# A change to a kernel

A Trainium2 kernel in raw Bass. Each change is traced through the code before it is run; then its result is given, and at the end why.

## The reference

~~~python
import numpy as np
import jax
import jax.numpy as jnp
def _softmax(x, axis=-1):
    return jax.nn.softmax(x, axis=axis)
def _gelu(x):
    return jax.nn.gelu(x, approximate=True)
def _silu(x):
    return jax.nn.silu(x)
def _sigmoid(x):
    return jax.nn.sigmoid(x)
def _layernorm(x, axis=-1, eps=1e-05):
    m = jnp.mean(x, axis=axis, keepdims=True)
    v = jnp.var(x, axis=axis, keepdims=True)
    return (x - m) / jnp.sqrt(v + eps)
def _scatter_add(tgt, idx, src, axis=0):
    return tgt.at[idx].add(src)
def _segment_sum(src, seg, n):
    return jax.ops.segment_sum(src, seg, n)
kernel_name = 'mk_macaron_d1_jaxref_r4_c47bcc'
def setup_inputs(seed: int=0):
    np.random.seed(seed)
    _w = jnp.asarray
    def _L0_attn_setup():
        import jax, jax.numpy as jnp
        import numpy as np
        BATCH, L, DM, N, R = (2, 512, 256, 16, 64)
        DT_MIN, DT_MAX = (0.001, 0.1)
        key = jax.random.key(seed)
        ks = jax.random.split(key, 6)
        x = jax.random.normal(ks[0], (BATCH, L, DM), jnp.float32)
        W_in = jax.random.normal(ks[1], (DM, 2 * N), jnp.float32) / np.sqrt(DM)
        b_in = jnp.zeros((2 * N,), jnp.float32)
        W_dt1 = jax.random.normal(ks[2], (DM, R), jnp.float32) / np.sqrt(DM)
        b_dt1 = jnp.zeros((R,), jnp.float32)
        dt_std = R ** (-0.5)
        W_dt2 = jax.random.uniform(ks[3], (R, DM), jnp.float32, minval=-dt_std, maxval=dt_std)
        u = jax.random.uniform(ks[4], (DM,), jnp.float32)
        dt0 = jnp.exp(u * (np.log(DT_MAX) - np.log(DT_MIN)) + np.log(DT_MIN))
        b_dt2 = dt0 + jnp.log(-jnp.expm1(-dt0))
        A_row = -(1.0 + jnp.arange(N, dtype=jnp.float32))
        A = jnp.tile(A_row[None, None, None, :], (1, 1, DM, 1))
        D = jnp.ones((DM,), jnp.float32)
        return {'x': x, 'W_in': W_in, 'b_in': b_in, 'W_dt1': W_dt1, 'b_dt1': b_dt1, 'W_dt2': W_dt2, 'b_dt2': b_dt2, 'A': A, 'D': D}
    _L0_attn_in = _L0_attn_setup()
    def _L0_ffn_setup():
        import jax, jax.numpy as jnp
        import numpy as np
        BLOCK_SIZE = 32
        FP6_E2M3_MAX = 7.5
        def _build_fp6_e2m3_grid():
            vals = set()
            for bits in range(64):
                s = bits >> 5 & 1
                e = bits >> 3 & 3
                m = bits & 7
                v = m / 8.0 if e == 0 else (1.0 + m / 8.0) * 2.0 ** (e - 1)
                vals.add(-v if s else v)
            return np.array(sorted(vals), dtype=np.float32)
        _GRID = jnp.asarray(_build_fp6_e2m3_grid())
        def _nearest_on_grid(x, grid):
            idx = jnp.clip(jnp.searchsorted(grid, x), 0, grid.shape[0] - 1)
            idx_lo = jnp.maximum(idx - 1, 0)
            v_hi = grid[idx]
            v_lo = grid[idx_lo]
            return jnp.where(jnp.abs(x - v_lo) <= jnp.abs(x - v_hi), v_lo, v_hi)
        def _mx_quantize(t, eps=1e-30):
            rows, K = t.shape
            blocks = t.reshape(rows, K // BLOCK_SIZE, BLOCK_SIZE)
            scales = jnp.maximum(jnp.max(jnp.abs(blocks), axis=-1) / FP6_E2M3_MAX, eps)
            q = _nearest_on_grid(blocks / scales[..., None], _GRID)
            return (q, scales)
        key = jax.random.key(seed)
        k1, k2, k3 = jax.random.split(key, 3)
        x = jax.random.normal(k1, (8, 2048, 256), dtype=jnp.float32)
        weight = jax.random.normal(k2, (256, 256), dtype=jnp.float32) * 0.02
        bias = jax.random.normal(k3, (256,), dtype=jnp.float32) * 0.02
        return {'x': x, 'weight': weight, 'bias': bias}
    _L0_ffn_in = _L0_ffn_setup()
    _d = {'L0_attn_x': _L0_attn_in['x'], 'L0_attn_W_in': _L0_attn_in['W_in'], 'L0_attn_b_in': _L0_attn_in['b_in'], 'L0_attn_W_dt1': _L0_attn_in['W_dt1'], 'L0_attn_b_dt1': _L0_attn_in['b_dt1'], 'L0_attn_W_dt2': _L0_attn_in['W_dt2'], 'L0_attn_b_dt2': _L0_attn_in['b_dt2'], 'L0_attn_A': _L0_attn_in['A'], 'L0_attn_D': _L0_attn_in['D'], 'L0_ffn_weight': _L0_ffn_in['weight'], 'L0_ffn_bias': _L0_ffn_in['bias']}
    _x0 = _d['L0_attn_x']
    _d['L0_attn_x'] = jax.random.normal(jax.random.fold_in(jax.random.key(seed), 1), (16, 512, 256), dtype=_x0.dtype)
    del _x0
    return _d
def reference(L0_attn_x, L0_attn_W_in, L0_attn_b_in, L0_attn_W_dt1, L0_attn_b_dt1, L0_attn_W_dt2, L0_attn_b_dt2, L0_attn_A, L0_attn_D, L0_ffn_weight, L0_ffn_bias):
    def _L0_attn_ref(x, W_in, b_in, W_dt1, b_dt1, W_dt2, b_dt2, A, D):
        import jax, jax.numpy as jnp
        import numpy as np
        BATCH, L, DM, N, R = (2, 512, 256, 16, 64)
        DT_MIN, DT_MAX = (0.001, 0.1)
        BC = x @ W_in + b_in
        Bm, Cm = (BC[..., :N], BC[..., N:])
        dt = jax.nn.softplus((x @ W_dt1 + b_dt1) @ W_dt2 + b_dt2)
        dt = jnp.clip(dt, 1e-07, 1000000.0)
        tmp = A * dt[..., None]
        A_bar = jnp.exp(tmp)
        B_barX = jnp.expm1(tmp) / tmp * dt[..., None] * Bm[:, :, None, :] * x[..., None]
        def combine(e1, e2):
            a1, b1 = e1
            a2, b2 = e2
            return (a1 * a2, a2 * b1 + b2)
        _, h = jax.lax.associative_scan(combine, (A_bar, B_barX), axis=1)
        return jnp.sum(h * Cm[:, :, None, :], axis=-1) + D * x
    def _L0_ffn_ref(x, weight, bias):
        import jax, jax.numpy as jnp
        import numpy as np
        BLOCK_SIZE = 32
        FP6_E2M3_MAX = 7.5
        def _build_fp6_e2m3_grid():
            vals = set()
            for bits in range(64):
                s = bits >> 5 & 1
                e = bits >> 3 & 3
                m = bits & 7
                v = m / 8.0 if e == 0 else (1.0 + m / 8.0) * 2.0 ** (e - 1)
                vals.add(-v if s else v)
            return np.array(sorted(vals), dtype=np.float32)
        _GRID = jnp.asarray(_build_fp6_e2m3_grid())
        def _nearest_on_grid(x, grid):
            idx = jnp.clip(jnp.searchsorted(grid, x), 0, grid.shape[0] - 1)
            idx_lo = jnp.maximum(idx - 1, 0)
            v_hi = grid[idx]
            v_lo = grid[idx_lo]
            return jnp.where(jnp.abs(x - v_lo) <= jnp.abs(x - v_hi), v_lo, v_hi)
        def _mx_quantize(t, eps=1e-30):
            rows, K = t.shape
            blocks = t.reshape(rows, K // BLOCK_SIZE, BLOCK_SIZE)
            scales = jnp.maximum(jnp.max(jnp.abs(blocks), axis=-1) / FP6_E2M3_MAX, eps)
            q = _nearest_on_grid(blocks / scales[..., None], _GRID)
            return (q, scales)
        batch_shape = x.shape[:-1]
        in_features = x.shape[-1]
        x2 = x.astype(jnp.float32).reshape(-1, in_features)
        w2 = weight.astype(jnp.float32)
        xq, xs = _mx_quantize(x2)
        wq, ws = _mx_quantize(w2)
        xd = (xq * xs[..., None]).reshape(x2.shape)
        wd = (wq * ws[..., None]).reshape(w2.shape)
        out = xd @ wd.T + bias
        return out.reshape(*batch_shape, -1)
    x = L0_attn_x
    x = x + 0.5 * _L0_ffn_ref(_layernorm(x, axis=-1), L0_ffn_weight, L0_ffn_bias)
    x = x + _L0_attn_ref(_layernorm(x, axis=-1), L0_attn_W_in, L0_attn_b_in, L0_attn_W_dt1, L0_attn_b_dt1, L0_attn_W_dt2, L0_attn_b_dt2, L0_attn_A, L0_attn_D)
    x = x + 0.5 * _L0_ffn_ref(_layernorm(x, axis=-1), L0_ffn_weight, L0_ffn_bias)
    return x
_drawn_inputs = setup_inputs
def setup_inputs(seed=0):
    import zlib
    import numpy as np
    out = dict(_drawn_inputs(seed))
    spreads = {'L0_attn_b_in': (0.0, 0.725), 'L0_attn_b_dt1': (0.0, 0.8), 'L0_attn_D': (1.0, 0.2)}
    factors = {'L0_ffn_bias': 3.801}
    for name, (base, spread) in spreads.items():
        noise = np.random.default_rng([zlib.crc32(name.encode()), seed]).standard_normal(out[name].shape)
        drawn = base * np.exp(spread * noise) if base else spread * noise
        out[name] = jnp.asarray(drawn.astype(out[name].dtype))
    for name, factor in factors.items():
        out[name] = (out[name] * factor).astype(out[name].dtype)
    return out
~~~

## The kernel

This version passes the check below. Parts that the changes do not touch are left out, as marked.

~~~python
import concourse.bass as bass
from concourse import mybir
from contextlib import ExitStack
BATCHES, SEQ, DM, NSTATE, RANK = 16, 512, 256, 16, 64
P = 128
TILES = SEQ // P
HALVES = DM // P
BLOCK = 32
BLOCKS = TILES * DM // BLOCK
CH = RANK + NSTATE
EPS = 1e-5
DEPTH = 4
LAG = 2
C_GROUP = 4
FP6_MAX = 7.5
CODE = 64.0
PRE_USES = ["f1_transpose0", "f1_transpose1", "f1_product0", "f1_product1",
            "z_transpose0", "z_transpose1", "project_ch", "project_b", "dt0", "dt1"]
POST_USES = ["y_transpose0", "y_transpose1", "f2_transpose0", "f2_transpose1", "f2_product0", "f2_product1"]
ALL_USES = POST_USES[0:2] + PRE_USES + POST_USES[2:6]
PROLOGUE, FIRST, MIDDLE, LAST, EPILOGUE = range(5)
def scratch_use(phase, b, use):
    if phase == PROLOGUE:
        start, at = 0, PRE_USES.index(use)
    elif phase == FIRST:
        start, at = len(PRE_USES), PRE_USES.index(use)
    else:
        start = 2 * len(PRE_USES) - len(ALL_USES) + b * len(ALL_USES)
        at = ALL_USES.index(use) if phase == MIDDLE else POST_USES.index(use)
        if phase == EPILOGUE:
            start += len(POST_USES)
    return at % 2, start // 2 + at // 2 if isinstance(start, int) else \
        b * (len(ALL_USES) // 2) + (len(PRE_USES) - len(ALL_USES) // 2 + at // 2)
def macaron_kernel(nc, x, W_in, b_in, W_dt1, b_dt1, W_dt2, b_dt2, A, D, W_ffn, b_ffn, out):
    f32, bf16, fp8 = mybir.dt.float32, mybir.dt.bfloat16, mybir.dt.float8e4
    ALU, ACT, AX = mybir.AluOpType, mybir.ActivationFunctionType, mybir.AxisListType
    with ExitStack() as ctx:
        def sb(name, shape, dt=f32):
            return ctx.enter_context(nc.sbuf_tensor(name, shape, dt))
        def bank(name):
            return ctx.enter_context(nc.psum_tensor(name, [P, 512], f32))
        def sem(name):
            return ctx.enter_context(nc.semaphore(name))
# ... lines 44 to 67 left out
        x_in = sb("x_in", [P, 2, TILES, DM])
        x_biased = sb("x_biased", [P, TILES, DM])
        x1 = sb("x1", [P, 2, TILES, DM])
        z = sb("z", [P, 2, TILES, DM])
        x2 = sb("x2", [P, TILES, DM])
# ... lines 73 to 96 left out
        norm1, norm_mix, norm2 = Norm("n1"), Norm("nm"), Norm("n2")
        quant1, quant2 = Quant("f1"), Quant("f2")
# ... lines 99 to 114 left out
        x_loaded = [sem("x_loaded0"), sem("x_loaded1")]
# ... lines 116 to 140 left out
        N_WEIGHTS = 16 * 14
        SETUP_BIAS = 1
        SETUP_W_SCALE = SETUP_BIAS + 3
        SETUP_W_CODE = SETUP_W_SCALE + 1
        SETUP_W_DEQ = SETUP_W_CODE + 1
        SETUP_DONE = SETUP_W_DEQ + 3
        c_rows = nc.dram_tensor("c_rows", (2, NSTATE, SEQ), f32, kind="Internal").ap()
        x_rows = x.rearrange("b (j p) c -> b p j c", p=P)
        out_rows = out.rearrange("b (j p) c -> b p j c", p=P)
        def turn(b, per, k):
            return b * per + k
        def loads_before(b, par):
            return b * 8 + (16 + 8 * par)
        def wait(engine, semaphore, value):
            if not isinstance(value, int) or value > 0:
                engine.wait_ge(semaphore, value)
        def cols(j):
            return slice(j * P, (j + 1) * P)
        def halfrows(t, h):
            return t[:, 2 * h:2 * h + 2, :]
        def spread_blocks(t, n):
            return t.unsqueeze(2).broadcast_to([P, n, BLOCK])
        def drive_program(engine, batch, slot_ahead, prepare, finish):
            prepare(0, 0)
            slot_ahead(0, 0, 0)
            batch(0, 0, FIRST)
            with engine.Fori(0, (BATCHES - 2) // 2) as i:
                batch(2 * i + 1, 1, MIDDLE)
                batch(2 * i + 2, 0, MIDDLE)
            batch(BATCHES - 1, 1, LAST)
            finish(BATCHES - 1, 1)
        block = ctx.enter_context(nc.Block())
        @block.sync
        def _(sp):
            for dst, src in [
                (w_rows[:, :, :], W_ffn.rearrange("(a p) k -> p a k", p=P)),
                (w_ch[:, :, 0:RANK], W_dt1.rearrange("(a p) n -> p a n", p=P)),
                (w_ch[:, :, RANK:CH], W_in[:, NSTATE:2 * NSTATE].rearrange("(a p) n -> p a n", p=P)),
# ... lines 179 to 188 left out
                (bias_raw[:, :], b_ffn.partition_broadcast(P)),
            ]:
                sp.dma_start(dst, src).then_inc(weights_in, 16)
            def load(c, par):
                sp.dma_start(x_in[:, par], x_rows[c]).then_inc(x_loaded[par], 16)
            def spread_c(b, par, g):
                if g:
                    wait(sp, products, turn(b, NSTATE, (g - 1) * C_GROUP))
                sp.dma_start(c_sb[:, g % 2], c_rows[par, g * C_GROUP:(g + 1) * C_GROUP, :]
                             .partition_broadcast(P)).then_inc(c_spread[g % 2], 16)
            def batch(b, par, phase):
                if phase != LAST:
                    load(b + 1, 1 - par)
                sp.wait_ge(abs_done, turn(b, 2, 1))
                wait(sp, products, turn(b, NSTATE, -C_GROUP))
                sp.dma_start(c_rows[par], ch_sb[RANK:CH, par, :]).then_inc(c_kept, 16)
                sp.wait_ge(c_kept, turn(b, 16, 16))
                for g in range(NSTATE // C_GROUP):
                    spread_c(b, par, g)
            load(0, 0)
            batch(0, 0, FIRST)
            with sp.Fori(0, (BATCHES - 2) // 2) as i:
                batch(2 * i + 1, 1, MIDDLE)
                batch(2 * i + 2, 0, MIDDLE)
            batch(BATCHES - 1, 1, LAST)
        @block.gpsimd
        def _(pool):
            nc.gpsimd.memset(ident[:, :], 0.0).then_inc(ident_done, 1)
# ... lines 217 to 220 left out
            nc.gpsimd.affine_select(out=ident[:, :], in_=ident[:, :], compare_op=ALU.not_equal, fill=1.0,
                                    base=0, pattern=[[-1, P]], channel_multiplier=1).then_inc(ident_done, 1)
            def newton(c, norm):
                v, y, t = norm.moments[:, :, 1], norm.root[:, 1, :], norm.newton
                pool.wait_ge(norm.root_done, turn(c, 2, 2))
# ... lines 226 to 235 left out
                nc.gpsimd.tensor_tensor(norm.rstd[:, :], t[:, 4], y, ALU.mult).then_inc(norm.rstd_steps, 1)
            def dequantise(c, q):
                pool.wait_ge(q.coded, turn(c, 1, 1))
                nc.gpsimd.tensor_tensor(pool_gate[:, :], eps[:, 0:1], eps[:, 0:1], ALU.add)
                nc.gpsimd.tensor_tensor(
                    q.rows[:, :, :].rearrange("p j (k e) -> p (j k) e", e=BLOCK),
                    q.code[:, :].rearrange("p (k e) -> p k e", e=BLOCK),
                    spread_blocks(q.scale[:, 1, :], BLOCKS), ALU.mult).then_inc(q.dequantised, 1)
            def bias_x(c, par, loads):
                pool.wait_ge(x_loaded[par], loads)
                wait(pool, norm_mix.stats_done, turn(c, 4, 0))
                nc.gpsimd.tensor_tensor(x_biased[:, :, :], x_in[:, par], bias_half[:, :].unsqueeze(1)
                                        .broadcast_to([P, TILES, DM]), ALU.add).then_inc(x_biased_done, 1)
            def bias_x2(c):
                pool.wait_ge(norm2.stats_done, turn(c, 4, 4))
                nc.gpsimd.tensor_tensor(x2_biased[:, :, :], x2[:, :, :], bias_half[:, :].unsqueeze(1)
                                        .broadcast_to([P, TILES, DM]), ALU.add).then_inc(x2_biased_done, 1)
            def softplus_sum(c, steps):
                if 0 in steps:
                    pool.wait_ge(round_done, turn(c, 1, 1))
                    nc.gpsimd.tensor_tensor(sp_sum[:, :, :], sp_exp[:, :, :], sp_sum[:, :, :],
                                            ALU.subtract).then_inc(soft_steps, 1)
                if 1 in steps:
                    pool.wait_ge(soft_steps, turn(c, 3, 1))
                    pool.wait_ge(ln_done, turn(c, 2, 2))
                    nc.gpsimd.tensor_tensor(sp_sum[:, :, :], sp_sum[:, :, :], sp_ln[:, :, :],
                                            ALU.add).then_inc(soft_steps, 1)
                if 2 in steps:
                    pool.wait_ge(soft_steps, turn(c, 3, 2))
                    nc.gpsimd.tensor_tensor(sp_sum[:, :, :], sp_sum[:, :, :], sp_relu[:, :, :],
                                            ALU.add).then_inc(soft_steps, 1)
# ... lines 267 to 271 left out
                nc.gpsimd.tensor_tensor(state[:, i], state[:, i], c_sb[:, g % 2, n % C_GROUP].unsqueeze(1)
                                        .broadcast_to([P, HALVES, SEQ]), ALU.mult).then_inc(products, 1)
            def batch(b, par, phase):
                pre, post = phase in (FIRST, MIDDLE), phase in (MIDDLE, LAST)
                for n in range(NSTATE):
                    product(b, n)
                    if pre and n == 0:
                        newton(b + 1, norm1)
                    if pre and n == 1:
                        bias_x(b + 1, 1 - par, loads_before(b, par))
                    if pre and n == 2:
                        dequantise(b + 1, quant1)
                    if post and n == 5:
                        newton(b - 1, norm2)
                    if pre and n == 6:
                        newton(b + 1, norm_mix)
                    if post and n == 8:
                        bias_x2(b - 1)
                    if post and n == 10:
                        dequantise(b - 1, quant2)
                    if pre and n in (12, 13):
                        softplus_sum(b + 1, (0,) if n == 12 else (1, 2))
            def prepare(c, par):
                pool.wait_ge(setup_dve, SETUP_BIAS)
                bias_x(c, par, 16)
                newton(c, norm1)
                dequantise(c, quant1)
                newton(c, norm_mix)
                softplus_sum(c, (0, 1, 2))
            def finish(c, par):
                bias_x2(c)
                newton(c, norm2)
                dequantise(c, quant2)
            drive_program(pool, batch, lambda b, par, n: None, prepare, finish)
        @block.scalar
        def _(act):
# ... lines 308 to 311 left out
            for h in range(HALVES):
                nc.scalar.activation(w_ffnT[:, h, :], scratch[0][:, h * DM:(h + 1) * DM], ACT.Copy,
                                     scale=0.5).then_inc(setup_act, 1)
            def root(c, norm):
                act.wait_ge(norm.moments_done, turn(c, 4, 4))
                nc.scalar.activation(norm.root[:, 0, :], norm.moments[:, :, 1], ACT.Ln,
                                     bias=eps[:, 0:1]).then_inc(norm.root_done, 1)
                act.wait_ge(norm.root_done, turn(c, 2, 1))
                nc.scalar.activation(norm.root[:, 1, :], norm.root[:, 0, :], ACT.Exp,
                                     scale=-0.5).then_inc(norm.root_done, 1)
            def drain(phase, b, use, dst):
                k, before = scratch_use(phase, b, use)
                act.wait_ge(scratch_filled[k], before + 1)
                nc.scalar.activation(dst, scratch[k][:, :], ACT.Copy).then_inc(scratch_drained[k], 1)
            def drain_ch(phase, b, par):
                k, before = scratch_use(phase, b, "project_ch")
                act.wait_ge(scratch_filled[k], before + 1)
                nc.scalar.activation(ch_sb[:, par], scratch[k][0:CH, :], ACT.Identity,
                                     bias=b_ch[:, 0:1]).then_inc(scratch_drained[k], 1)
# ... lines 331 to 341 left out
            def slot(b, par, n):
                i = n % DEPTH
                if n == 0:
                    act.wait_ge(norm_mix.normed, turn(b, 4, 4))
                wait(act, bz_transposed, turn(b, NSTATE, n + 1 - DEPTH))
                for j in range(TILES):
# ... lines 348 to 355 left out
            def store(phase, b, c, par):
# ... lines 357 to 359 left out
                act.dma_start(out_rows[c], x3[:, par]).then_inc(x3_free[par], 16)
            def copy_y(c):
                act.wait_ge(reduced, turn(c, NSTATE, NSTATE))
                for h in range(HALVES):
                    nc.scalar.activation(y_sb[:, h], y_acc[h][:, :], ACT.Copy).then_inc(y_copied, 1)
            def batch(b, par, phase):
                pre, post = phase in (FIRST, MIDDLE), phase in (MIDDLE, LAST)
                for n in range(NSTATE):
                    if n < NSTATE - 2:
                        slot(b, par, n + 2)
                    if pre and n == 0:
                        root(b + 1, norm1)
                    if post and n == 1:
                        copy_y(b - 1)
                    if pre and n == 4:
                        drain(phase, b, "f1_transpose0", quant1.deqT[:, 0])
                        drain(phase, b, "f1_transpose1", quant1.deqT[:, 1])
                    if post and n == 5:
                        root(b - 1, norm2)
                    if pre and n == 6:
                        root(b + 1, norm_mix)
                    if pre and n == 8:
                        drain(phase, b, "z_transpose0", zT[:, 1 - par, 0])
                        drain(phase, b, "z_transpose1", zT[:, 1 - par, 1])
                    if pre and n == 9:
                        drain_ch(phase, b, 1 - par)
                    if pre and n == 10:
                        softplus(phase, b, b + 1, 0)
                        softplus(phase, b, b + 1, 1)
                    if post and n == 12:
                        drain(phase, b, "f2_transpose0", quant2.deqT[:, 0])
                        drain(phase, b, "f2_transpose1", quant2.deqT[:, 1])
                if pre:
                    first_slots(b + 1, 1 - par)
                if post:
                    store(phase, b, b - 1, 1 - par)
# ... lines 396 to 398 left out
            def prepare(c, par):
                root(c, norm1)
                drain(PROLOGUE, c, "f1_transpose0", quant1.deqT[:, 0])
                drain(PROLOGUE, c, "f1_transpose1", quant1.deqT[:, 1])
                root(c, norm_mix)
                drain(PROLOGUE, c, "z_transpose0", zT[:, par, 0])
                drain(PROLOGUE, c, "z_transpose1", zT[:, par, 1])
                drain_ch(PROLOGUE, c, par)
                softplus(PROLOGUE, c, c, 0)
                softplus(PROLOGUE, c, c, 1)
            def finish(c, par):
                copy_y(c)
                root(c, norm2)
                drain(EPILOGUE, c, "f2_transpose0", quant2.deqT[:, 0])
                drain(EPILOGUE, c, "f2_transpose1", quant2.deqT[:, 1])
                store(EPILOGUE, c, c, par)
                for k in range(2):
                    act.wait_ge(x3_free[k], 16 + 16 * BATCHES // 2)
            drive_program(act, batch, lambda b, par, n: first_slots(b, par), prepare, finish)
        @block.vector
        def _(dve):
            def link(instruction, count):
                instruction.then_inc(setup_dve, 1)
                dve.wait_ge(setup_dve, count)
            def gate(semaphore, value):
                dve.wait_ge(semaphore, value)
                nc.vector.memset(dve_gate[:, :], 0.0)
            def scales(rows, scale, blocks, semaphore, base):
                nc.vector.tensor_reduce(scale[:, 0, :], rows.rearrange("p j (k e) -> p (j k) e", e=BLOCK), AX.X,
                                        ALU.max, apply_absolute_value=True).then_inc(semaphore, 1)
                dve.wait_ge(semaphore, base + 1)
                nc.vector.tensor_scalar(scale[:, 1, :], scale[:, 0, :], CODE / FP6_MAX, CODE * 1e-30,
                                        ALU.mult, ALU.max).then_inc(semaphore, 1)
                dve.wait_ge(semaphore, base + 2)
                nc.vector.reciprocal(scale[:, 2, :], scale[:, 1, :]).then_inc(semaphore, 1)
                gate(semaphore, base + 3)
# ... lines 435 to 455 left out
            def moments(c, rows, norm):
                for j in range(TILES):
                    nc.vector.bn_stats(norm.stats[:, j, :], rows[:, j, :]).then_inc(norm.stats_done, 1)
                gate(norm.stats_done, turn(c, 4, 4))
                for j in range(TILES):
                    nc.vector.bn_aggr(norm.moments[:, j, :], norm.stats[:, j, :]).then_inc(norm.moments_done, 1)
            def normalise(c, dst, rows, norm):
                dve.wait_ge(norm.rstd_steps, turn(c, 6, 6))
                for j in range(TILES):
                    nc.vector.tensor_scalar(dst[:, j, :], rows[:, j, :], norm.moments[:, j, 0:1],
                                            norm.rstd[:, j:j + 1], ALU.subtract, ALU.mult).then_inc(norm.normed, 1)
            def quantise_scales(c, q, norm):
                dve.wait_ge(norm.normed, turn(c, 4, 4))
                scales(q.rows[:, :, :], q.scale, BLOCKS, q.scale_steps, turn(c, 3, 0))
            def quantise_codes(q):
                encode(q.rows[:, :, :], q.code[:, :], q.scale, BLOCKS).then_inc(q.coded, 1)
# ... lines 472 to 480 left out
            def add_ffn1(phase, b, c, par):
                dve.wait_ge(x_biased_done, turn(c, 1, 1))
                for h in range(2):
                    drain_sum(phase, b, f"f1_product{h}", halfrows(x1[:, par], h), halfrows(x_biased, h))
                summed(phase, b, "f1_product")
            def add_mixer(phase, b, c, par):
                for h in range(2):
                    drain_sum(phase, b, f"y_transpose{h}", halfrows(x2, h), halfrows(x1[:, par], h))
                summed(phase, b, "y_transpose")
            def add_ffn2(phase, b, c, par, stores):
                dve.wait_ge(x2_biased_done, turn(c, 1, 1))
                dve.wait_ge(x3_free[par], stores)
                for h in range(2):
                    drain_sum(phase, b, f"f2_product{h}", halfrows(x3[:, par], h), halfrows(x2_biased, h))
            def take_b(phase, b, c, par):
                k, before = scratch_use(phase, b, "project_b")
                dve.wait_ge(scratch_filled[k], before + 1)
                nc.vector.tensor_tensor(b_rows[:, par], scratch[k][:, 0:TILES * NSTATE]
                                        .rearrange("p (j n) -> p j n", j=TILES),
                                        b_b[:, :].unsqueeze(1).broadcast_to([P, TILES, NSTATE]),
                                        ALU.add).then_inc(scratch_drained[k], 1)
            def softplus_round(c):
                dve.wait_ge(exp_done, turn(c, 2, 2))
                nc.vector.tensor_scalar(sp_sum[:, :, :], sp_exp[:, :, :], 1.0, -1.0, ALU.add,
                                        ALU.add).then_inc(round_done, 1)
            def clip_dt(c, par):
                dve.wait_ge(soft_steps, turn(c, 3, 3))
                nc.vector.tensor_scalar(dt_sb[:, par], sp_sum[:, :, :], 1e-7, 1e6, ALU.max, ALU.min).then_inc(dt_ready, 1)
            def slot(b, n):
                i, k = n % 2, n % DEPTH
                dve.wait_ge(bz_transposed, turn(b, NSTATE, n + 1))
                for h in range(HALVES):
                    dve.wait_ge(decay_ready, turn(b, 2 * NSTATE, 2 * n + h + 1))
                    nc.vector.scalar_tensor_tensor(drive[i][h][:, :], decay[:, k, h], -1.0, drive[i][h][:, :],
                                                   ALU.add, ALU.mult).then_inc(drive_ready, 1)
                wait(dve, reduced, turn(b, NSTATE, n + 1 - DEPTH))
                for h in range(HALVES):
                    dve.wait_ge(drive_ready, turn(b, 2 * NSTATE, 2 * n + h + 1))
                    nc.vector.tensor_tensor_scan(state[:, k, h], decay[:, k, h], drive[i][h][:, :], 0.0,
                                                 ALU.mult, ALU.add).then_inc(scanned, 1)
            def batch(b, par, phase):
                pre, post = phase in (FIRST, MIDDLE), phase in (MIDDLE, LAST)
                for n in range(NSTATE):
                    slot(b, n)
                    if pre and n == 0:
                        dve.wait_ge(x_loaded[1 - par], loads_before(b, par))
                        moments(b + 1, x_in[:, 1 - par], norm1)
                    if pre and n == 1:
                        normalise(b + 1, quant1.rows, x_in[:, 1 - par], norm1)
                        quantise_scales(b + 1, quant1, norm1)
                    if pre and n == 2:
                        quantise_codes(quant1)
                    if post and n == 4:
                        add_mixer(phase, b, b - 1, 1 - par)
                    if post and n == 5:
                        moments(b - 1, x2, norm2)
                    if pre and n == 6:
                        add_ffn1(phase, b, b + 1, 1 - par)
                        moments(b + 1, x1[:, 1 - par], norm_mix)
                    if pre and n == 7:
                        normalise(b + 1, z[:, 1 - par], x1[:, 1 - par], norm_mix)
                    if post and n == 8:
                        normalise(b - 1, quant2.rows, x2, norm2)
                    if post and n == 9:
                        quantise_scales(b - 1, quant2, norm2)
                    if post and n == 10:
                        quantise_codes(quant2)
                    if pre and n == 10:
                        take_b(phase, b, b + 1, 1 - par)
                    if pre and n == 12:
                        softplus_round(b + 1)
                    if pre and n == 14:
                        clip_dt(b + 1, 1 - par)
                    if post and n == 15:
                        add_ffn2(phase, b, b - 1, 1 - par, turn(b, 8, 8 * par))
            def prepare(c, par):
                dve.wait_ge(x_loaded[par], 16)
                moments(c, x_in[:, par], norm1)
                normalise(c, quant1.rows, x_in[:, par], norm1)
                quantise_scales(c, quant1, norm1)
                quantise_codes(quant1)
                add_ffn1(PROLOGUE, c, c, par)
                moments(c, x1[:, par], norm_mix)
                normalise(c, z[:, par], x1[:, par], norm_mix)
                take_b(PROLOGUE, c, c, par)
                softplus_round(c)
                clip_dt(c, par)
            def finish(c, par):
                add_mixer(EPILOGUE, c, c, par)
                moments(c, x2, norm2)
                normalise(c, quant2.rows, x2, norm2)
                quantise_scales(c, quant2, norm2)
                quantise_codes(quant2)
                add_ffn2(EPILOGUE, c, c, par, 16 + 8 * (c - par))
            drive_program(dve, batch, lambda b, par, n: None, prepare, finish)
        @block.tensor
        def _(pe):
# ... lines 578 to 583 left out
            pe.wait_ge(setup_act, HALVES)
            def take(phase, b, use):
                k, before = scratch_use(phase, b, use)
                wait(pe, scratch_drained[k], before)
                return k
            def after(phase, b, use):
                k, before = scratch_use(phase, b, use)
                pe.wait_ge(scratch_drained[k], before + 1)
            def transposes(phase, b, use, sources):
                k = take(phase, b, use)
                for j, source in enumerate(sources):
                    last = nc.tensor.transpose(scratch[k][:, cols(j)], source, ident[:, :])
                last.then_inc(scratch_filled[k], 1)
            def ffn_transposes(phase, b, c, which, q):
                pe.wait_ge(q.dequantised, turn(c, 1, 1))
                for h in range(HALVES):
                    transposes(phase, b, f"{which}_transpose{h}", [q.rows[:, j, cols(h)] for j in range(TILES)])
            def ffn_products(phase, b, which, q):
                for h in range(HALVES):
                    after(phase, b, f"{which}_transpose{h}")
                for pair in range(2):
                    k = take(phase, b, f"{which}_product{pair}")
                    for j in range(2):
                        for h in range(HALVES):
                            last = nc.tensor.matmul(scratch[k][:, j * DM:(j + 1) * DM], q.deqT[:, h, cols(2 * pair + j)],
                                                    w_ffnT[:, h, :], start=h == 0, stop=h == HALVES - 1)
                    last.then_inc(scratch_filled[k], 1)
            def z_transposes(phase, b, c, par):
                pe.wait_ge(norm_mix.normed, turn(c, 4, 4))
                for h in range(HALVES):
                    transposes(phase, b, f"z_transpose{h}", [z[:, par, j, cols(h)] for j in range(TILES)])
# ... lines 615 to 639 left out
            def slot(b, par, n):
                i, r = n % 2, n % DEPTH
                pe.wait_ge(bz_ready, turn(b, TILES * NSTATE, TILES * (n + 1)))
                wait(pe, scanned, turn(b, 2 * NSTATE, 2 * n - 2))
                for h in range(HALVES):
                    for j in range(TILES):
                        last = nc.tensor.transpose(drive[i][h][:, cols(j)], bz_rows[:, r, j, cols(h)], ident[:, :])
                last.then_inc(bz_transposed, 1)
# ... lines 648 to 656 left out
                                            start=False, stop=n == NSTATE - 1)
                last.then_inc(reduced, 1)
            def batch(b, par, phase):
                pre, post = phase in (FIRST, MIDDLE), phase in (MIDDLE, LAST)
                for n in range(NSTATE):
                    if n < NSTATE - 1:
                        slot(b, par, n + 1)
                    if n >= LAG:
                        reduce(b, par, n - LAG)
                    elif post:
                        reduce(b - 1, 1 - par, NSTATE - LAG + n)
                    if post and n == 3:
                        y_transposes(phase, b, b - 1)
                    if pre and n == 4:
                        ffn_transposes(phase, b, b + 1, "f1", quant1)
                    if pre and n == 5:
                        ffn_products(phase, b, "f1", quant1)
                    if pre and n == 8:
                        z_transposes(phase, b, b + 1, 1 - par)
                    if pre and n == 9:
                        project(phase, b, 1 - par)
                    if pre and n == 10:
                        project_dt(phase, b, 1 - par)
                    if post and n == 12:
                        ffn_transposes(phase, b, b - 1, "f2", quant2)
                    if post and n == 13:
                        ffn_products(phase, b, "f2", quant2)
                if pre:
                    slot(b + 1, 1 - par, 0)
            def prepare(c, par):
                ffn_transposes(PROLOGUE, c, c, "f1", quant1)
                ffn_products(PROLOGUE, c, "f1", quant1)
                z_transposes(PROLOGUE, c, c, par)
                project(PROLOGUE, c, par)
                project_dt(PROLOGUE, c, par)
            def finish(c, par):
                for n in range(NSTATE - LAG, NSTATE):
                    reduce(c, par, n)
                y_transposes(EPILOGUE, c, c)
                ffn_transposes(EPILOGUE, c, c, "f2", quant2)
                ffn_products(EPILOGUE, c, "f2", quant2)
            drive_program(pe, batch, slot, prepare, finish)
INPUTS = ["x", "W_in", "b_in", "W_dt1", "b_dt1", "W_dt2", "b_dt2", "A", "D", "weight", "bias"]
def kernel(**inputs):
# ... lines 701 to 705 left out
    for name in INPUTS:
# ... lines 707 to 709 left out
        args.append(nc.dram_tensor(name, a.shape, mybir.dt.from_np(a.dtype), kind="ExternalInput").ap())
    out = nc.dram_tensor("out", (BATCHES, SEQ, DM), mybir.dt.float32, kind="ExternalOutput").ap()
# ... lines 712 to 715 left out
~~~

## The check

Each version is built for the chip and then run in the instruction-level simulator with its race detector on. The run must end, and the outputs must be finite and agree with the reference within bounds. A version can fail by a data race, a semaphore race, a deadlock, NaN or inf, wrong values, a read of memory that it has not written, or a refusal by the build. The simulator fills memory that was never written with NaN and refuses most reads of bytes that still belong to an earlier tile.

## Change 1, to the kernel above

~~~diff
--- before.py
+++ after.py
@@ -17,8 +17,8 @@
 PRE_USES = ["f1_transpose0", "f1_transpose1", "f1_product0", "f1_product1",
             "z_transpose0", "z_transpose1", "project_ch", "project_b", "dt0", "dt1"]
 POST_USES = ["y_transpose0", "y_transpose1", "f2_transpose0", "f2_transpose1", "f2_product0", "f2_product1"]
-ALL_USES = POST_USES[0:2] + PRE_USES + POST_USES[2:6]
-PROLOGUE, FIRST, MIDDLE, LAST, EPILOGUE = range(5)
+ALL_USES = PRE_USES[0:4] + POST_USES[0:2] + PRE_USES[4:10] + POST_USES[2:6]
+PROLOGUE, FIRST, MIDDLE, BEFORE_LAST, LAST, EPILOGUE = range(6)
 def scratch_use(phase, b, use):
     if phase == PROLOGUE:
         start, at = 0, PRE_USES.index(use)
@@ -26,7 +26,7 @@
         start, at = len(PRE_USES), PRE_USES.index(use)
     else:
         start = 2 * len(PRE_USES) - len(ALL_USES) + b * len(ALL_USES)
-        at = ALL_USES.index(use) if phase == MIDDLE else POST_USES.index(use)
+        at = ALL_USES.index(use) if phase in (MIDDLE, BEFORE_LAST) else POST_USES.index(use)
         if phase == EPILOGUE:
             start += len(POST_USES)
     return at % 2, start // 2 + at // 2 if isinstance(start, int) else \
@@ -149,8 +149,8 @@
         out_rows = out.rearrange("b (j p) c -> b p j c", p=P)
         def turn(b, per, k):
             return b * per + k
-        def loads_before(b, par):
-            return b * 8 + (16 + 8 * par)
+        def loads_ahead(b, par):
+            return b * 8 + (32 - 8 * par)
         def wait(engine, semaphore, value):
             if not isinstance(value, int) or value > 0:
                 engine.wait_ge(semaphore, value)
@@ -160,18 +160,26 @@
             return t[:, 2 * h:2 * h + 2, :]
         def spread_blocks(t, n):
             return t.unsqueeze(2).broadcast_to([P, n, BLOCK])
+        def steps(phase):
+            return (phase in (FIRST, MIDDLE, BEFORE_LAST), phase in (MIDDLE, BEFORE_LAST, LAST),
+                    phase in (FIRST, MIDDLE))
         def drive_program(engine, batch, slot_ahead, prepare, finish):
             prepare(0, 0)
             slot_ahead(0, 0, 0)
             batch(0, 0, FIRST)
-            with engine.Fori(0, (BATCHES - 2) // 2) as i:
+            with engine.Fori(0, (BATCHES - 4) // 2) as i:
                 batch(2 * i + 1, 1, MIDDLE)
                 batch(2 * i + 2, 0, MIDDLE)
+            batch(BATCHES - 3, 1, MIDDLE)
+            batch(BATCHES - 2, 0, BEFORE_LAST)
             batch(BATCHES - 1, 1, LAST)
             finish(BATCHES - 1, 1)
         block = ctx.enter_context(nc.Block())
         @block.sync
         def _(sp):
+            def load(c, par):
+                sp.dma_start(x_in[:, par], x_rows[c]).then_inc(x_loaded[par], 16)
+            load(0, 0)
             for dst, src in [
                 (w_rows[:, :, :], W_ffn.rearrange("(a p) k -> p a k", p=P)),
                 (w_ch[:, :, 0:RANK], W_dt1.rearrange("(a p) n -> p a n", p=P)),
@@ -189,27 +197,27 @@
                 (bias_raw[:, :], b_ffn.partition_broadcast(P)),
             ]:
                 sp.dma_start(dst, src).then_inc(weights_in, 16)
-            def load(c, par):
-                sp.dma_start(x_in[:, par], x_rows[c]).then_inc(x_loaded[par], 16)
             def spread_c(b, par, g):
                 if g:
                     wait(sp, products, turn(b, NSTATE, (g - 1) * C_GROUP))
                 sp.dma_start(c_sb[:, g % 2], c_rows[par, g * C_GROUP:(g + 1) * C_GROUP, :]
                              .partition_broadcast(P)).then_inc(c_spread[g % 2], 16)
             def batch(b, par, phase):
-                if phase != LAST:
-                    load(b + 1, 1 - par)
                 sp.wait_ge(abs_done, turn(b, 2, 1))
+                if phase in (FIRST, MIDDLE):
+                    load(b + 2, par)
                 wait(sp, products, turn(b, NSTATE, -C_GROUP))
                 sp.dma_start(c_rows[par], ch_sb[RANK:CH, par, :]).then_inc(c_kept, 16)
                 sp.wait_ge(c_kept, turn(b, 16, 16))
                 for g in range(NSTATE // C_GROUP):
                     spread_c(b, par, g)
-            load(0, 0)
+            load(1, 1)
             batch(0, 0, FIRST)
-            with sp.Fori(0, (BATCHES - 2) // 2) as i:
+            with sp.Fori(0, (BATCHES - 4) // 2) as i:
                 batch(2 * i + 1, 1, MIDDLE)
                 batch(2 * i + 2, 0, MIDDLE)
+            batch(BATCHES - 3, 1, MIDDLE)
+            batch(BATCHES - 2, 0, BEFORE_LAST)
             batch(BATCHES - 1, 1, LAST)
         @block.gpsimd
         def _(pool):
@@ -250,17 +258,17 @@
                 pool.wait_ge(norm2.stats_done, turn(c, 4, 4))
                 nc.gpsimd.tensor_tensor(x2_biased[:, :, :], x2[:, :, :], bias_half[:, :].unsqueeze(1)
                                         .broadcast_to([P, TILES, DM]), ALU.add).then_inc(x2_biased_done, 1)
-            def softplus_sum(c, steps):
-                if 0 in steps:
+            def softplus_sum(c, step):
+                if step == 0:
                     pool.wait_ge(round_done, turn(c, 1, 1))
                     nc.gpsimd.tensor_tensor(sp_sum[:, :, :], sp_exp[:, :, :], sp_sum[:, :, :],
                                             ALU.subtract).then_inc(soft_steps, 1)
-                if 1 in steps:
+                if step == 1:
                     pool.wait_ge(soft_steps, turn(c, 3, 1))
                     pool.wait_ge(ln_done, turn(c, 2, 2))
                     nc.gpsimd.tensor_tensor(sp_sum[:, :, :], sp_sum[:, :, :], sp_ln[:, :, :],
                                             ALU.add).then_inc(soft_steps, 1)
-                if 2 in steps:
+                if step == 2:
                     pool.wait_ge(soft_steps, turn(c, 3, 2))
                     nc.gpsimd.tensor_tensor(sp_sum[:, :, :], sp_sum[:, :, :], sp_relu[:, :, :],
                                             ALU.add).then_inc(soft_steps, 1)
@@ -272,32 +280,36 @@
                 nc.gpsimd.tensor_tensor(state[:, i], state[:, i], c_sb[:, g % 2, n % C_GROUP].unsqueeze(1)
                                         .broadcast_to([P, HALVES, SEQ]), ALU.mult).then_inc(products, 1)
             def batch(b, par, phase):
-                pre, post = phase in (FIRST, MIDDLE), phase in (MIDDLE, LAST)
+                pre, post, ahead = steps(phase)
                 for n in range(NSTATE):
                     product(b, n)
-                    if pre and n == 0:
-                        newton(b + 1, norm1)
-                    if pre and n == 1:
-                        bias_x(b + 1, 1 - par, loads_before(b, par))
-                    if pre and n == 2:
-                        dequantise(b + 1, quant1)
+                    if ahead and n == 1:
+                        bias_x(b + 2, par, loads_ahead(b, par))
+                    if pre and n == 3:
+                        newton(b + 1, norm_mix)
+                    if post and n == 4:
+                        bias_x2(b - 1)
                     if post and n == 5:
                         newton(b - 1, norm2)
-                    if pre and n == 6:
-                        newton(b + 1, norm_mix)
                     if post and n == 8:
-                        bias_x2(b - 1)
-                    if post and n == 10:
                         dequantise(b - 1, quant2)
-                    if pre and n in (12, 13):
-                        softplus_sum(b + 1, (0,) if n == 12 else (1, 2))
+                    if pre and n in (9, 10, 11):
+                        softplus_sum(b + 1, n - 9)
+                    if ahead and n == 11:
+                        newton(b + 2, norm1)
+                    if ahead and n == 14:
+                        dequantise(b + 2, quant1)
             def prepare(c, par):
                 pool.wait_ge(setup_dve, SETUP_BIAS)
                 bias_x(c, par, 16)
                 newton(c, norm1)
                 dequantise(c, quant1)
                 newton(c, norm_mix)
-                softplus_sum(c, (0, 1, 2))
+                newton(c + 1, norm1)
+                bias_x(c + 1, 1 - par, 16)
+                dequantise(c + 1, quant1)
+                for step in range(3):
+                    softplus_sum(c, step)
             def finish(c, par):
                 bias_x2(c)
                 newton(c, norm2)
@@ -363,32 +375,31 @@
                 for h in range(HALVES):
                     nc.scalar.activation(y_sb[:, h], y_acc[h][:, :], ACT.Copy).then_inc(y_copied, 1)
             def batch(b, par, phase):
-                pre, post = phase in (FIRST, MIDDLE), phase in (MIDDLE, LAST)
+                pre, post, ahead = steps(phase)
                 for n in range(NSTATE):
                     if n < NSTATE - 2:
                         slot(b, par, n + 2)
-                    if pre and n == 0:
-                        root(b + 1, norm1)
-                    if post and n == 1:
+                    if pre and n == 1:
+                        drain(phase, b, "f1_transpose0", quant1.deqT[:, 0])
+                        drain(phase, b, "f1_transpose1", quant1.deqT[:, 1])
+                    if post and n == 2:
                         copy_y(b - 1)
                     if pre and n == 4:
-                        drain(phase, b, "f1_transpose0", quant1.deqT[:, 0])
-                        drain(phase, b, "f1_transpose1", quant1.deqT[:, 1])
-                    if post and n == 5:
+                        root(b + 1, norm_mix)
+                    if post and n == 6:
                         root(b - 1, norm2)
                     if pre and n == 6:
-                        root(b + 1, norm_mix)
-                    if pre and n == 8:
                         drain(phase, b, "z_transpose0", zT[:, 1 - par, 0])
                         drain(phase, b, "z_transpose1", zT[:, 1 - par, 1])
-                    if pre and n == 9:
+                    if pre and n == 7:
                         drain_ch(phase, b, 1 - par)
-                    if pre and n == 10:
-                        softplus(phase, b, b + 1, 0)
-                        softplus(phase, b, b + 1, 1)
-                    if post and n == 12:
+                    if pre and n in (8, 9):
+                        softplus(phase, b, b + 1, n - 8)
+                    if post and n == 11:
                         drain(phase, b, "f2_transpose0", quant2.deqT[:, 0])
                         drain(phase, b, "f2_transpose1", quant2.deqT[:, 1])
+                    if ahead and n == 12:
+                        root(b + 2, norm1)
                 if pre:
                     first_slots(b + 1, 1 - par)
                 if post:
@@ -401,6 +412,7 @@
                 drain(PROLOGUE, c, "f1_transpose0", quant1.deqT[:, 0])
                 drain(PROLOGUE, c, "f1_transpose1", quant1.deqT[:, 1])
                 root(c, norm_mix)
+                root(c + 1, norm1)
                 drain(PROLOGUE, c, "z_transpose0", zT[:, par, 0])
                 drain(PROLOGUE, c, "z_transpose1", zT[:, par, 1])
                 drain_ch(PROLOGUE, c, par)
@@ -519,40 +531,41 @@
                     nc.vector.tensor_tensor_scan(state[:, k, h], decay[:, k, h], drive[i][h][:, :], 0.0,
                                                  ALU.mult, ALU.add).then_inc(scanned, 1)
             def batch(b, par, phase):
-                pre, post = phase in (FIRST, MIDDLE), phase in (MIDDLE, LAST)
+                pre, post, ahead = steps(phase)
                 for n in range(NSTATE):
                     slot(b, n)
-                    if pre and n == 0:
-                        dve.wait_ge(x_loaded[1 - par], loads_before(b, par))
-                        moments(b + 1, x_in[:, 1 - par], norm1)
-                    if pre and n == 1:
-                        normalise(b + 1, quant1.rows, x_in[:, 1 - par], norm1)
-                        quantise_scales(b + 1, quant1, norm1)
                     if pre and n == 2:
-                        quantise_codes(quant1)
+                        add_ffn1(phase, b, b + 1, 1 - par)
+                        moments(b + 1, x1[:, 1 - par], norm_mix)
+                    if post and n == 3:
+                        add_mixer(phase, b, b - 1, 1 - par)
+                    if pre and n == 4:
+                        normalise(b + 1, z[:, 1 - par], x1[:, 1 - par], norm_mix)
                     if post and n == 4:
-                        add_mixer(phase, b, b - 1, 1 - par)
-                    if post and n == 5:
                         moments(b - 1, x2, norm2)
                     if pre and n == 6:
-                        add_ffn1(phase, b, b + 1, 1 - par)
-                        moments(b + 1, x1[:, 1 - par], norm_mix)
-                    if pre and n == 7:
-                        normalise(b + 1, z[:, 1 - par], x1[:, 1 - par], norm_mix)
+                        take_b(phase, b, b + 1, 1 - par)
+                    if post and n == 6:
+                        normalise(b - 1, quant2.rows, x2, norm2)
+                    if post and n == 7:
+                        quantise_scales(b - 1, quant2, norm2)
                     if post and n == 8:
-                        normalise(b - 1, quant2.rows, x2, norm2)
-                    if post and n == 9:
-                        quantise_scales(b - 1, quant2, norm2)
-                    if post and n == 10:
                         quantise_codes(quant2)
-                    if pre and n == 10:
-                        take_b(phase, b, b + 1, 1 - par)
-                    if pre and n == 12:
+                    if pre and n == 9:
                         softplus_round(b + 1)
-                    if pre and n == 14:
+                    if ahead and n == 10:
+                        dve.wait_ge(x_loaded[par], loads_ahead(b, par))
+                        moments(b + 2, x_in[:, par], norm1)
+                    if post and n == 12:
+                        add_ffn2(phase, b, b - 1, 1 - par, turn(b, 8, 8 * par))
+                    if ahead and n == 12:
+                        normalise(b + 2, quant1.rows, x_in[:, par], norm1)
+                    if ahead and n == 13:
+                        quantise_scales(b + 2, quant1, norm1)
+                    if pre and n == 13:
                         clip_dt(b + 1, 1 - par)
-                    if post and n == 15:
-                        add_ffn2(phase, b, b - 1, 1 - par, turn(b, 8, 8 * par))
+                    if ahead and n == 14:
+                        quantise_codes(quant1)
             def prepare(c, par):
                 dve.wait_ge(x_loaded[par], 16)
                 moments(c, x_in[:, par], norm1)
@@ -562,7 +575,12 @@
                 add_ffn1(PROLOGUE, c, c, par)
                 moments(c, x1[:, par], norm_mix)
                 normalise(c, z[:, par], x1[:, par], norm_mix)
+                dve.wait_ge(x_loaded[1 - par], 16)
+                moments(c + 1, x_in[:, 1 - par], norm1)
                 take_b(PROLOGUE, c, c, par)
+                normalise(c + 1, quant1.rows, x_in[:, 1 - par], norm1)
+                quantise_scales(c + 1, quant1, norm1)
+                quantise_codes(quant1)
                 softplus_round(c)
                 clip_dt(c, par)
             def finish(c, par):
@@ -657,7 +675,7 @@
                                             start=False, stop=n == NSTATE - 1)
                 last.then_inc(reduced, 1)
             def batch(b, par, phase):
-                pre, post = phase in (FIRST, MIDDLE), phase in (MIDDLE, LAST)
+                pre, post, ahead = steps(phase)
                 for n in range(NSTATE):
                     if n < NSTATE - 1:
                         slot(b, par, n + 1)
@@ -665,21 +683,21 @@
                         reduce(b, par, n - LAG)
                     elif post:
                         reduce(b - 1, 1 - par, NSTATE - LAG + n)
+                    if pre and n == 0:
+                        ffn_transposes(phase, b, b + 1, "f1", quant1)
+                    if pre and n == 2:
+                        ffn_products(phase, b, "f1", quant1)
                     if post and n == 3:
                         y_transposes(phase, b, b - 1)
-                    if pre and n == 4:
-                        ffn_transposes(phase, b, b + 1, "f1", quant1)
                     if pre and n == 5:
-                        ffn_products(phase, b, "f1", quant1)
-                    if pre and n == 8:
                         z_transposes(phase, b, b + 1, 1 - par)
-                    if pre and n == 9:
+                    if pre and n == 6:
                         project(phase, b, 1 - par)
-                    if pre and n == 10:
+                    if pre and n == 7:
                         project_dt(phase, b, 1 - par)
-                    if post and n == 12:
+                    if post and n == 10:
                         ffn_transposes(phase, b, b - 1, "f2", quant2)
-                    if post and n == 13:
+                    if post and n == 11:
                         ffn_products(phase, b, "f2", quant2)
                 if pre:
                     slot(b + 1, 1 - par, 0)
~~~

### Trace

1. The diff, in its order:
   - `ALL_USES` puts f1 before y, and `BEFORE_LAST` joins the phases: scratch banks 0/1, `scratch_filled`, `scratch_drained`.
   - `loads_ahead`: thresholds of `x_loaded`. New helper `steps(phase)`.
   - `drive_program` and SP: loop of 6 trips, then batches 13, 14, 15 apart.
   - SP: `load(0, 0)` first, `load(1, 1)`, then `load(b + 2, par)` after `abs_done`: `x_in`.
   - Pool: bias, norm1 and quant1 now for b+2, most others earlier; softplus split: `x_biased`, `quant1`, `sp_sum`.
   - ACT: drains, roots and `copy_y` moved.
   - DVE: norm1/quant1 for b+2; `add_ffn1` at n=2, `add_mixer` at n=3, others moved: `x1`, `x2`, `z`.
   - PE: f1 at n=0/2, y at n=3, z/project at 5 to 7, f2 at 10/11.

2. Does the scratch order match PE's order? PE in a MIDDLE batch issues f1 transposes (n=0), f1 products (2), y (3), z (5), ch and b (6), dt (7), f2 transposes (10), f2 products (11), which is the new list of 16. `start` is 4+16b: b=1 gives 20, after 10 prologue and 10 FIRST uses. b=15 gives 244 = 20+14·16, and EPILOGUE 250. Batch 13, now a plain int, takes `start//2 + at//2` = 106 + at//2; the symbolic branch would give 8·13+2 = 106. `BEFORE_LAST` uses `ALL_USES`. The indices agree.

3. Load counts. Bank 0 receives batches 0, 2, 4; at b=0 `loads_ahead(0,0)` = 32, the second load. At b=1, 8+32−8 = 32, the second load of bank 1. At b=13, 104+24 = 128, the eighth load (batch 15). Prologue waits of 16 cover batches 0 and 1. The counts hold.

4. Can `load(b + 2, par)` overwrite batch b's rows while they are read? It follows `sp.wait_ge(abs_done, turn(b, 2, 1))`. By its place `abs_done` comes from batch b's softplus, whose body is left out. That softplus follows `project_dt`, the z transposes, `norm_mix` and `add_ffn1(b)`, which waits `x_biased_done`; f1's product likewise follows `normalise` of x_in through coded and dequantised. On this reading both readers have finished, and one load at a time counts on each semaphore.

5. Does `bias_x(b + 2)` at Pool n=1 overwrite `x_biased` before `add_ffn1(b+1)` reads it? It waits `norm_mix.stats_done` of 4(b+2). The last four increments come from `moments(b + 1, x1[:, 1 - par], norm_mix)`, issued after `add_ffn1` and its `summed`. For b=1 the threshold is 12, reached only by batch 2's statistics. The single buffer is kept.

6. Can that wait close a cycle? Pool at n=1 has already issued products 0 and 1. DVE n=2 needs PE's f1 product at n=2, after `reduce(b,0)`, which needs product 0, and ACT's drains at n=1 of the transposes PE made at n=0. Those need `dequantised` of b+1, made at Pool n=14 of the batch before. PE `slot(b,par,3)` needs scanned of 4, from DVE slots 0 and 1. No edge returns to Pool's wait.

7. The further chain: DVE n=4 normalise needs Pool newton at n=3, ACT root at n=4 and moments at DVE n=2. Pool `bias_x2` at n=4 needs DVE moments at n=4. newton norm2 at n=5 needs ACT n=6, and DVE uses it at n=6. PE n=5, ACT n=6, PE n=6, ACT n=7, PE n=7, ACT n=8/9 follow in turn. DVE moments at n=10 feed ACT root at n=12, Pool newton at n=11 and DVE normalise at n=12; ACT slot 14 before that root needs only bz_transposed of 11 among the printed waits. No cycle appears in printed lines.

8. quant1 ahead: `normalise(b + 2, quant1.rows, …)` at DVE n=12 overwrites rows PE transposed at n=0. `add_ffn1(b+1)` on DVE at n=2 consumed products made after those transposes, so the reads are over. In the prologue the same order stands. `deqT` is refilled at ACT n=1 of the next batch, long after the products. Closed.

9. ch, z and `zT` of b+1 share parity with b−1. `copy_y(b-1)` at ACT n=2 waits all 16 reductions of b−1, ahead of `drain_ch` at n=7 and the zT drains at n=6. `z[:, 1 - par]` is rewritten at DVE n=4; its printed reader is the z transpose of b−1, whose result was used a batch earlier (the reads in ACT `slot` are left out).

10. `x1` has two slots by parity. Is batch b−1's slot still wanted when b+1 is written? The DVE lines in order are now:
    `if pre and n == 2: add_ffn1(phase, b, b + 1, 1 - par)`, writing `halfrows(x1[:, par], h)` with its parameter par = 1−par;
    `if post and n == 3: add_mixer(phase, b, b - 1, 1 - par)`, reading `halfrows(x1[:, par], h)` with the same 1−par.
    Before, the mixer ran at n=4 and `add_ffn1` at n=6, so the read came first. Now the write comes first.

11. By hand:
    - Prologue writes x1[0] with batch 0; batch 0 (FIRST, par 0) writes x1[1] with batch 1 and has no mixer.
    - Batch 1 (MIDDLE, par 1): at n=2 x1[0] receives batch 2. At n=3 `add_mixer(1, batch 0, 0)` adds batch 0's y to x1[0], which is batch 2's residual.
    - Batch 2 (par 0): x1[1] receives batch 3, then batch 1's mixer reads it.
    - Batch 14 (BEFORE_LAST, par 0): x1[1] receives batch 15, then batch 13 is summed with it.
    - Batch 15 (LAST) has no `pre`; x1[1] is not rewritten, but its mixer is for batch 14 in x1[0], intact. The epilogue reads x1[1], batch 15, intact.
    So outputs 0 to 13 use another batch's residual.

12. Could an ordering line or a copy save it? `x1` is allocated `[P, 2, TILES, DM]` and no printed line copies it. `drain_sum` and `summed` are left out; the first is handed destination and source explicitly, and the arguments alone decide which slot is read. Both instructions are on DVE in program order, with `summed`, statistics and `gate` between them, so this shows as order, not as an unordered access. The bytes were written, so no NaN arises, and sizes stay of the normal order.

13. Weighing: the scratch order, load counts, `x_biased` and the wait chains close on the printed lines. The `x1` overwrite happens on every schedule from batch 1 on, and the residual differs by values of order one, far beyond tolerance. The forecast is that the run ends with finite but wrong outputs.

Verdict before the run: it gives wrong values (chance of passing: 3 in 100).

### Result

The version gave wrong values.

~~~text
output 0 (16, 512, 256): relative error 6.504e-01 (under 2e-2 is asked for); farthest at (3, 304, 178): 3.0170748233795166 for -5.046594619750977
~~~

## Trying a fix

Steps 10 and 11 found it. Output 0's relative error, 6.504e-01 against 2e-2, fits their swapped residual; the farthest element, batch 3 of (3, 304, 178), is among the affected batches. The read must precede the write without closing a wait cycle through scratch banks, so PE and `ALL_USES` must move too.

~~~diff
--- before.py
+++ after.py
@@ -18,5 +18,5 @@
             "z_transpose0", "z_transpose1", "project_ch", "project_b", "dt0", "dt1"]
 POST_USES = ["y_transpose0", "y_transpose1", "f2_transpose0", "f2_transpose1", "f2_product0", "f2_product1"]
-ALL_USES = PRE_USES[0:4] + POST_USES[0:2] + PRE_USES[4:10] + POST_USES[2:6]
+ALL_USES = PRE_USES[0:2] + POST_USES[0:2] + PRE_USES[2:10] + POST_USES[2:6]
 PROLOGUE, FIRST, MIDDLE, BEFORE_LAST, LAST, EPILOGUE = range(6)
 def scratch_use(phase, b, use):
@@ -535,9 +535,9 @@
                 for n in range(NSTATE):
                     slot(b, n)
+                    if post and n == 2:
+                        add_mixer(phase, b, b - 1, 1 - par)
                     if pre and n == 2:
                         add_ffn1(phase, b, b + 1, 1 - par)
                         moments(b + 1, x1[:, 1 - par], norm_mix)
-                    if post and n == 3:
-                        add_mixer(phase, b, b - 1, 1 - par)
                     if pre and n == 4:
                         normalise(b + 1, z[:, 1 - par], x1[:, 1 - par], norm_mix)
@@ -686,8 +686,8 @@
                     if pre and n == 0:
                         ffn_transposes(phase, b, b + 1, "f1", quant1)
+                    if post and n == 2:
+                        y_transposes(phase, b, b - 1)
                     if pre and n == 2:
                         ffn_products(phase, b, "f1", quant1)
-                    if post and n == 3:
-                        y_transposes(phase, b, b - 1)
                     if pre and n == 5:
                         z_transposes(phase, b, b + 1, 1 - par)
~~~

DVE now reads batch b-1's `x1` slot before `add_ffn1` fills it. PE and the scratch list both run f1 transposes, y, f1 products, with bank parity and totals unchanged. The new risk is a cycle: y at n=2 needs ACT's drains at n=1 and `copy_y` at n=2, which need PE only through n=1, so none shows. Left-out waits in `reduce`, `y_transposes` and `summed` remain the main uncertainty; a pass is likely. Chance of passing: 88 in 100.

The patched version passed the check.

The run confirms that reading `x1` before its refill cures the fault, and no second fault showed; the patched version was not run on a chip. The three hunks were tested only together, and the wait argument rested partly on left-out lines. It gives up part of change 1's order: f1 transposes still come before y, but f1 products now queue behind the y transposes, which follow `copy_y`. Where space allows, a third `x1` slot could separate the batches instead.

## Why change 1 failed

The rule comes from the code: a slot of a two-slot buffer may be refilled only after the last reader of the batch it held. The earlier kernel kept it by order on the vector queue, with `add_mixer` at n=4 and `add_ffn1` at n=6. A chip would go wrong too (not run), since the instructions themselves name the wrong data in program order.

The trace in hindsight. Steps 10 and 11 decided it, and a recount of the slots bears them out. The scratch numbers (20, 244, 250, 106) and load thresholds (32, 32, 128) recompute correctly; the patch reorders uses inside `ALL_USES` but leaves its length and the bank parities, so those numbers stand. Step 4 rested on the left-out softplus for `abs_done`, step 9 on the left-out reads in `slot`, step 12 on `drain_sum`, and steps 6 and 7 on printed waits and partly on left-out lines. The first run reached the comparison with finite values, as step 12 expected, and the patched version passed the whole check. Neither run proves each left-out line.

To carry over. When a change moves work for batch b+1 earlier past work for batch b−1, check every parity-indexed two-slot buffer for a last read of the old batch that now follows the new write, or that nothing orders before it any more, whether the two are on one engine or on two.
